# A change to a kernel

A Trainium2 kernel in raw Bass. Each change is traced through the code before it is run; then its result is given, and at the end why.

## The inputs

The reference program's inputs, by name, type and shape:

~~~text
L0_attn_x: float32 [16, 256, 128]
L0_attn_Wq: float32 [128, 128]
L0_attn_bq: float32 [128]
L0_attn_Wk: float32 [128, 128]
L0_attn_bk: float32 [128]
L0_attn_Wv: float32 [128, 128]
L0_attn_bv: float32 [128]
L0_attn_Wo: float32 [128, 128]
L0_attn_bo: float32 [128]
L0_ffn_wqkv: float32 [2, 128, 1536]
L0_ffn_q_scale: float32 [2, 64]
L0_ffn_k_scale: float32 [2, 64]
L0_ffn_wo: float32 [2, 512, 128]
L0_ffn_ln_g: float32 [2, 128]
L0_ffn_ln_b: float32 [2, 128]
L0_ffn_w1: float32 [2, 128, 682]
L0_ffn_b1: float32 [2, 682]
L0_ffn_w2: float32 [2, 341, 128]
L0_ffn_b2: float32 [2, 128]
~~~

## The kernel

This version passes the check below. Parts that the changes do not touch are left out, as marked.

~~~python
from contextlib import ExitStack
import numpy as np
import concourse.bass as bass
from concourse import mybir
F32 = mybir.dt.float32
F32R = mybir.dt.float32r
BF16 = mybir.dt.bfloat16
ALU = mybir.AluOpType
ACT = mybir.ActivationFunctionType
AX = mybir.AxisListType.X
# ... lines 11 to 17 stand in the diff
INNER = LOCAL_HEADS * LOCAL_D
HID = int(C * 4 * 2 / 3)
FULL_HEADS, FULL_D = 16, 8
PAD_D = 32
CHUNKS = INNER // P
HALF = C // 2
HID_ROWS = [min(P, HID - P * n) for n in range((HID + P - 1) // P)]
HC = len(HID_ROWS)
EPS = 1e-5
NORM_FLOOR = 1e-12
MASKED = -1e30
LOCAL_KEY0 = P - WINDOW
LOCAL_COLS = P + T - LOCAL_KEY0
# ... lines 31 to 37 stand in the diff
QKV_LAYER = {"enter": 0, "mid": 1, "from_full": 0}
def heads_of(phase):
# ... lines 40 to 109 stand in the diff
    kind = step[0]
    out = {
        "S": {"scores_ready": 1, "max_ready": 1, "probs_ready": 1},
        "N": {"vector_step": 1, "probs_scaled": 1},
        "T": {"probs_turned": 1, "turned_copied": 1},
# ... lines 115 to 122 stand in the diff
        "WOF": {"state_ready": 1},
        "XADD": {"x_ready": 1},
        "STATE": {"state_set": 1},
        "SPLIT": {"vector_step": 1, "split_ready": 1},
        "Q": {"squares_ready": 1, "squares_summed": 1, "rope_parts": 1, "vector_step": 1, "pool_step": 2, "rope_ready": 1},
        "VAL": {"values_ready": 1},
        "VALF": {"values_ready": 1},
        "R": {"qk_ready": 1},
        "QF": {"qk_ready": 1},
    }[kind].copy()
# ... lines 133 to 148 stand in the diff
    return {step: n for n, step in enumerate(x for x in ORDER if x[0] in kinds)}
HEAD_NO = numbered({"S"})
DENSE_NO = numbered(DENSE)
ROPE_NO = numbered({"Q"})
HEAD_AT = {n: step for step, n in HEAD_NO.items()}
V_BEFORE = {}
# ... lines 155 to 161 stand in the diff
    return HEAD_NO[("S",) + step[1:]]
def last_step(kinds, step):
    here = ORDER.index(step)
    for x in reversed(ORDER[:here]):
        if x[0] in kinds and x[1] == step[1]:
            return x
    raise ValueError(step)
def macaron(nc: bass.Bass, a, out):
    with ExitStack() as ctx:
        def sb(name, shape, dt=F32):
            return ctx.enter_context(nc.sbuf_tensor(name, shape, dt))
        def psum(name):
# ... lines 174 to 184 stand in the diff
        w1_lo = sb("w1_lo", [P, LAYERS, 2 * HID], F32R)
        wf_hi = sb("wf_hi", [P, 3, FULL_HEADS * PAD_D], F32R)
        wf_lo = sb("wf_lo", [P, 3, FULL_HEADS * PAD_D], F32R)
        wo = sb("wo", [P, LAYERS, CHUNKS, C])
        w2 = sb("w2", [P, LAYERS, HC, C])
        wof = sb("wof", [P, CHUNKS, C])
        lng = sb("lng", [P, LAYERS])
        lnb = sb("lnb", [P, LAYERS])
        b1 = sb("b1", [P, LAYERS, 2 * HC])
        b1f = sb("b1f", [P, LAYERS, 2 * HC])
# ... lines 195 to 243 stand in the diff
        w_loaded = sem("w_loaded")
        f_loaded = sem("f_loaded")
        x_loaded = [sem(f"x_loaded{s}") for s in range(STREAMS)]
        stored = [sem(f"stored{s}") for s in range(STREAMS)]
# ... lines 248 to 252 left out
        sems = {name: sem(name) for name in TOTAL}
        def need(eng, i, name, step, back=0):
            eng.wait_ge(sems[name], i * TOTAL[name] + (NTH[name][step] - back))
        block = ctx.enter_context(nc.Block())
# ... lines 257 to 263 stand in the diff
            at = P * (n % HC) + (HID if n >= HC else 0)
            return at, HID_ROWS[n % HC]
        @block.sync
        def _(sp):
            def load_x(n, s):
                sp.dma_start(x_in[s][:], x_dram[n, s]).then_inc(x_loaded[s], 16)
# ... lines 270 to 272 left out
            def load(dst, src):
                sp.dma_start(dst, src).then_inc(w_loaded, 16)
                return 1
            with nc.allow_non_contiguous_dma(reason="bias columns, once"):
# ... lines 277 to 283 stand in the diff
                for m, w in enumerate(("L0_attn_Wq", "L0_attn_Wk", "L0_attn_Wv")):
                    n += load(stagef[:, m], a[w])
                for l in range(LAYERS):
# ... lines 287 to 297 left out
                sp.wait_ge(pads_cleared, 1)
                m = 0
                for j in range(P // PAD_D):
                    rows = slice(PAD_D * j, PAD_D * j + FULL_D)
                    for b, name in enumerate(("L0_attn_bq", "L0_attn_bk", "L0_attn_bv")):
                        sp.dma_start(biasf[rows, b, :], a[name].rearrange("(c j d) -> j d c", j=4, d=FULL_D)[j]).then_inc(f_loaded, 16)
                        m += 1
                    sp.dma_start(wof[rows], a["L0_attn_Wo"].rearrange("(c j d) n -> j d c n", j=4, d=FULL_D)[j]).then_inc(f_loaded, 16)
                    m += 1
# ... lines 307 to 313 stand in the diff
                    load_x(i + 1, s)
                for s in range(STREAMS):
                    store(i, s)
# ... lines 317 to 323 stand in the diff
            nc.gpsimd.memset(biasf[:], 0.0)
            nc.gpsimd.memset(wof[:], 0.0).then_inc(pads_cleared, 1)
            nc.gpsimd.memset(ident[:], 0.0)
# ... lines 327 to 330 left out
            nc.gpsimd.memset(probs_local[:], 0.0).then_inc(cleared, 1)
            pool.wait_ge(cleared, 1)
            n = 1
            def select(t, base, step, chan, op, fill):
                nonlocal n
                nc.gpsimd.affine_select(out=t, in_=t, compare_op=op, fill=fill, base=base,
                                        pattern=[[step, t.shape[1]]], channel_multiplier=chan).then_inc(cleared, 1)
# ... lines 338 to 347 left out
            assert n == 1 + N_SELECTS
            def norm_scale(i, step):
                s = step[1]
# ... lines 351 to 363 stand in the diff
                                        roped_raw[:, u].rearrange("p (h d) -> p h d", d=LOCAL_D),
# ... lines 365 to 389 stand in the diff
            def copy_turned(i, step):
                g = head_no(step)
                need(act, i, "probs_turned", step)
# ... lines 393 to 396 left out
                nc.scalar.activation(turned[:, g % TURNED, 0:cols], ps_turned[g % 2][:, 0:cols],
                                     ACT.Copy).then_inc(sems["turned_copied"], 1)
            def copy_heads(i, step):
                s, ph, n = step[1:]
                need(act, i, "heads_summed", step)
                if is_full(ph):
                    c = n // 2
                    nc.scalar.activation(o_t[s][:, c], ps_heads[:, 0:T], ACT.Identity,
                                         bias=biasf[:, 2, c:c + 1]).then_inc(sems["heads_copied"], 1)
                else:
                    nc.scalar.activation(o_t[s][:, n], ps_heads[:, 0:T], ACT.Copy).then_inc(sems["heads_copied"], 1)
            def dense(i, step):
# ... lines 409 to 411 left out
                if kind == "STATE":
                    nc.scalar.activation(state[s][0:HALF, 0:T], bank[0:HALF, 0:T], ACT.Copy)
                    nc.scalar.activation(state[s][HALF:C, 1:T + 1], bank[HALF:C, 0:T], ACT.Copy).then_inc(sems["state_set"], 1)
                if kind == "LNT":
# ... lines 416 to 424 stand in the diff
                    dst = (q_t if n % 2 == 0 else k_t)[s]
                    nc.scalar.activation(dst[:, :, P * (n // 2):P * (n // 2 + 1)],
                                         bank[:].rearrange("p (c q) -> p c q", c=CHUNKS), ACT.Copy).then_inc(sems["qk_ready"], 1)
                if kind == "QF":
                    dst, scale = ((q_t, FULL_SCALE), (k_t, 1.0))[n // 2]
                    for m in range(2):
                        c = 2 * (n % 2) + m
                        last = nc.scalar.activation(dst[s][:, c], bank[:, T * m:T * (m + 1)], ACT.Identity,
                                                    bias=biasf[:, n // 2, c:c + 1], scale=scale)
# ... lines 434 to 451 stand in the diff
        def _(dve):
            links = [0]
            def link(ins):
                links[0] += 1
# ... lines 456 to 463 stand in the diff
            for l in range(LAYERS):
                nc.vector.tensor_copy(wqkv_hi[:, l], stage[:, l])
                nc.vector.tensor_scalar(scaled1[:, l], stage1[:, l], lng[:, l:l + 1], None, ALU.mult)
# ... lines 467 to 482 left out
            for l in range(LAYERS):
                for m in range(2 * HC):
                    rows = w1_cols(m)[1]
                    nc.vector.tensor_tensor(b1f[0:rows, l, m:m + 1], b1[0:rows, l, m:m + 1],
                                            ps_heads[0:rows, 2 * HC * l + m:2 * HC * l + m + 1], ALU.add)
            dve.wait_ge(f_loaded, 16 * N_FLOADS)
            nc.vector.tensor_scalar(biasf[:, 0], biasf[:, 0], FULL_SCALE, None, ALU.mult).then_inc(weights_ready, 1)
# ... lines 490 to 503 stand in the diff
                need(dve, i, "vector_step", step)
                nc.vector.tensor_scalar(probs[:, u, 0:P], probs[:, u, 0:P], prob_inv[:, u, 0:1], None, ALU.mult)
                nc.vector.tensor_scalar(probs[:, u, at:P + T], probs[:, u, at:P + T], prob_inv[:, u, 1:2], None,
                                        ALU.mult).then_inc(sems["probs_scaled"], 1)
            def layer_norm(i, step, source):
                s = step[1]
                for t in range(TILES):
                    last = nc.vector.bn_stats(bn[s][:, t], source[t])
                last.then_inc(sems["vector_step"], 1)
                need(dve, i, "vector_step", step, 1)
                nc.vector.memset(var_eps[s][:], 0.0)
                for t in range(TILES):
                    last = nc.vector.bn_aggr(mean_var[s][:, t], bn[s][:, t])
# ... lines 517 to 523 stand in the diff
                last.then_inc(sems["normed"], 1)
            def add_to_state(s, bank, dst, bias):
                for rows, at in ((slice(0, HALF), 0), (slice(HALF, C), 1)):
# ... lines 527 to 530 left out
                    else:
                        last = nc.vector.scalar_tensor_tensor(out=new, in0=bank[rows, 0:T], scalar=bias[rows], in1=old,
                                                              op0=ALU.add, op1=ALU.add)
                last.then_inc(sems["state_ready"], 1)
            def dense(i, step):
                kind, s, ph, n = step
                bank = ps_dense[DENSE_NO[step] % DENSE_BANKS] if kind in DENSE else None
# ... lines 538 to 548 stand in the diff
                    else:
                        need(dve, i, "state_ready", last_step({"W2"}, step))
                    nc.vector.tensor_copy(h_hi[s][:], state[s][:, 0:T]).then_inc(sems["vector_step"], 1)
                    need(dve, i, "vector_step", step)
                    nc.vector.tensor_tensor(h_lo[s][:], state[s][:, 0:T], h_hi[s][:].bitcast(F32),
                                            ALU.subtract).then_inc(sems["split_ready"], 1)
                elif kind == "LNT":
                    need(dve, i, "high_ready", step)
                    nc.vector.tensor_tensor(h_lo[s][:], bank[:, 0:T], h_hi[s][:].bitcast(F32),
                                            ALU.subtract).then_inc(sems["split_ready"], 1)
                elif kind == "Q":
# ... lines 560 to 568 stand in the diff
                                            bank[:].rearrange("p (h d) -> p h d", d=LOCAL_D),
                                            table[:, 0, m:m + 1].to_broadcast([P, LOCAL_HEADS, LOCAL_D]), ALU.mult)
                    need(dve, i, "vector_step", step)
                    nc.vector.tensor_scalar(sums_floor[:, u], sums[:, u], NORM_FLOOR * NORM_FLOOR, None,
                                            ALU.max).then_inc(sems["squares_summed"], 1)
                    hd = LOCAL_D // 2
                    for half in range(2):
                        dst, src = hd * half, hd * (1 - half)
                        last = nc.vector.tensor_tensor(
                            part_sin[:, u].rearrange("p (h d) -> p h d", d=LOCAL_D)[:, :, dst:dst + hd],
                            bank[:].rearrange("p (h d) -> p h d", d=LOCAL_D)[:, :, src:src + hd],
                            table[:, 1, m:m + 1, dst:dst + hd].to_broadcast([P, LOCAL_HEADS, hd]), ALU.mult)
                    last.then_inc(sems["rope_parts"], 1)
# ... lines 582 to 589 stand in the diff
                    if kind == "WO":
                        add_to_state(s, bank, None, None)
                    if kind == "LNH":
                        layer_norm(i, step, [bank[:, P * t:P * (t + 1)] for t in range(TILES)])
                    if kind == "W2":
                        l = DENSE_LAYER[what]
                        add_to_state(s, bank, y_t[s] if l == LAYERS - 1 else None, b2[:, l:l + 1])
# ... lines 597 to 616 stand in the diff
            pe.wait_ge(w_loaded, 16 * N_WLOADS)
            for l in range(LAYERS):
                for m in range(2 * HC):
                    at, rows = w1_cols(m)
                    last = nc.tensor.matmul(ps_heads[0:rows, 2 * HC * l + m:2 * HC * l + m + 1], stage1[:, l, at:at + rows],
                                            lnb[:, l:l + 1], start=True, stop=True)
            last.then_inc(fold_summed, 1)
            pe.wait_ge(weights_ready, 1)
            pe.wait_ge(cleared, 1 + N_SELECTS)
            def split_matmul(dst, hi, lo, w_hi, w_lo, moving_weights):
                for n, (h, w) in enumerate(((hi, w_hi), (lo, w_hi), (hi, w_lo))):
                    lhs, rhs = (h, w) if moving_weights else (w, h)
                    last = nc.tensor.matmul(dst, lhs, rhs, start=(n == 0), stop=(n == 2))
                return last
# ... lines 631 to 641 stand in the diff
                else:
                    cols, mask, per, rows, key0 = LOCAL_COLS, mask_local, 2, LOCAL_D, LOCAL_KEY0
                    at = LOCAL_D * (h % per)
                q, k = q_t[s][at:at + rows, h // per], k_t[s][at:at + rows, h // per]
                for part, tok, keys in ((slice(0, P), slice(0, P), slice(0, P)), (slice(P, cols), slice(P, T), slice(key0, T))):
                    nc.tensor.matmul(bank[:, part], ident_b[:], mask[:, part], start=True, stop=False)
                    last = nc.tensor.matmul(bank[:, part], q[:, tok], k[:, keys], start=False, stop=True)
# ... lines 649 to 655 stand in the diff
                if is_full(step[2]):
                    for n in range(3):
                        last = nc.tensor.transpose(bank[:, P * n:P * (n + 1)], probs_full[:, u, P * n:P * (n + 1)], ident[:])
# ... lines 659 to 662 left out
                last.then_inc(sems["probs_turned"], 1)
            def values(i, step):
# ... lines 665 to 682 left out
                last.then_inc(sems["heads_summed"], 1)
            def dense(i, step):
                kind, s, ph, n = step
                what = PHASES[ph][1]
                no = DENSE_NO[step]
# ... lines 688 to 693 stand in the diff
                    w = wof if kind == "WOF" else wo[:, DENSE_LAYER[what]]
                    for c in range(CHUNKS):
                        last = nc.tensor.matmul(bank[:, 0:T], w[:, c], o_t[s][:, c], start=(c == 0), stop=(c == CHUNKS - 1))
                if kind == "LNH":
                    need(pe, i, "state_ready", last_step({"WO"}, step))
# ... lines 699 to 705 stand in the diff
                    need(pe, i, "state_ready", last_step({"W2", "WOF"}, step))
                    for t in range(TILES):
                        last = nc.tensor.transpose(bank[:, P * t:P * (t + 1)], y_t[s][:, P * t:P * (t + 1)], ident[:])
# ... lines 709 to 711 left out
                if kind == "W1":
                    l = DENSE_LAYER[what]
                    for m, at0 in ((HC + n, 0), (n, T)):
                        at, rows = w1_cols(m)
                        last = split_matmul(bank[0:rows, at0:at0 + T], hi[:], lo[:], w1_hi[:, l, at:at + rows],
                                            w1_lo[:, l, at:at + rows], False)
                if kind == "W2":
# ... lines 719 to 725 stand in the diff
                    tok, cols = slice(P * t, P * (t + 1)), slice(INNER * m, INNER * (m + 1))
                    last = split_matmul(bank[:], hi[:, tok], lo[:, tok], wqkv_hi[:, l, cols], wqkv_lo[:, l, cols], True)
                if kind == "VALF":
                    tok = slice(P * n, P * (n + 1))
                    last = split_matmul(bank[:], hi[:, tok], lo[:, tok], wf_hi[:, 2], wf_lo[:, 2], True)
                if kind == "QF":
                    for m in range(2):
                        c = 2 * (n % 2) + m
                        cols = slice(P * c, P * (c + 1))
                        last = split_matmul(bank[:, T * m:T * (m + 1)], hi[:], lo[:], wf_hi[:, n // 2, cols],
# ... lines 736 to 742 stand in the diff
            with pe.Fori(0, ITERS) as i:
                for step in ORDER:
# ... lines 745 to 783 left out
~~~

## The check

Each version is built for the chip and then run in the instruction-level simulator with its race detector on. The run must end, and the outputs must be finite and agree with the reference within bounds. A version can fail by a data race, a semaphore race, a deadlock, NaN or inf, wrong values, a read of memory that it has not written, or a refusal by the build. The simulator fills memory that was never written with NaN and refuses most reads of bytes that still belong to an earlier tile. The race detector takes semaphore waits and drains, with what follows from them, as order. Queue order serves between TensorE's matmuls and transposes, except in the row-tile case below; on another engine it does not order a compute instruction's write after an earlier compute instruction's read, whatever the distance. It also counts as data races, when nothing orders them, two engines on one PSUM bank and 32-partition quadrant, reads included; two matmuls from different row tiles of one tiling mode into one bank and quadrant; and two Pool instructions in which different Q7 cores both read or both write the same 16 partitions, the cores being counted from each operand's start partition. A wait on an engine's compute instruction covers its earlier compute instructions. Most reads of SBUF or PSUM bytes last written under another tensor's name are refused, padding included.

## Change 1, to the kernel above

~~~diff
--- before.py
+++ after.py
@@ -11,7 +11,7 @@
 P = 128
 SEQS, T, C = 16, 256, 128
 TILES = T // P
-STREAMS = 2
+STREAMS = 4
 LAYERS = 2
 LOCAL_HEADS, LOCAL_D = 8, 64
 WINDOW = 64
@@ -31,7 +31,10 @@
 FULL_COLS = P + T
 FULL_SCALE = float(np.float32(1.0) / np.sqrt(np.float32(FULL_D)))
 DENSE_BANKS = 3
-TURNED = 4
+SCORE_BANKS = 2
+PROBS = 4
+TURNED = 6
+ROPES = 2
 PHASES = [("D", "enter"), ("A", 0), ("D", "mid"), ("A", 1), ("D", "to_full"), ("A", "full"),
           ("D", "from_full"), ("A", 0), ("D", "mid"), ("A", 1), ("D", "leave")]
 DENSE_LAYER = {"mid": 0, "to_full": 1, "leave": 1}
@@ -40,70 +43,82 @@
     return FULL_HEADS if PHASES[phase][1] == "full" else LOCAL_HEADS
 def is_full(phase):
     return PHASES[phase][1] == "full"
-def head_steps(s, ph):
-    n = heads_of(ph)
-    rounds = []
-    for k in range(n + 3):
-        r = []
-        if k < n:
-            r.append(("S", s, ph, k))
-        if k >= 3 and k % 2 == 1 and k - 2 < n + 1:
-            r.append(("V", s, ph, (k - 3) // 2))
-        if 1 <= k <= n:
-            r.append(("N", s, ph, k - 1))
-            r.append(("T", s, ph, k - 1))
-        if r:
-            rounds.append(r)
-    return rounds
-def dense_steps(s, ph):
+DEPTH = 2
+def dense_parts(s, ph):
     what = PHASES[ph][1]
-    st = []
+    front, back = [], []
     if what == "enter":
-        st += [("COPY", s, ph, 0)]
+        front += [("COPY", s, ph, 0)]
     if what in DENSE_LAYER:
-        st += [("WO", s, ph, 0), ("LNH", s, ph, 0), ("LNT", s, ph, 0)]
-        st += [("W1", s, ph, n) for n in range(HC)] + [("W2", s, ph, 0)]
+        front += [("WO", s, ph, 0), ("LNH", s, ph, 0), ("NORM", s, ph, 0), ("LNT", s, ph, 0)]
+        front += [("W1", s, ph, n) for n in range(HC)] + [("W2", s, ph, 0)]
     if what == "from_full":
-        st += [("WOF", s, ph, 0)]
+        front += [("WOF", s, ph, 0)]
     if what in ("to_full", "from_full", "leave"):
-        st += [("XADD", s, ph, 0)]
+        front += [("XADD", s, ph, 0)]
     if what in ("enter", "to_full", "from_full"):
-        st += [("LNX", s, ph, 0)]
+        front += [("LNX", s, ph, 0), ("NORM", s, ph, 1)]
     if what in ("enter", "from_full"):
-        st += [("STATE", s, ph, 0)]
+        front += [("STATE", s, ph, 0)]
     if what in QKV_LAYER:
-        st += [("SPLIT", s, ph, 0)]
-        st += [("Q", s, ph, 0), ("Q", s, ph, 1), ("VAL", s, ph, 0), ("Q", s, ph, 2), ("R", s, ph, 0),
-               ("Q", s, ph, 3), ("R", s, ph, 1), ("VAL", s, ph, 1), ("R", s, ph, 2), ("R", s, ph, 3)]
+        front += [("SPLIT", s, ph, 0)]
+        back += [("Q", s, ph, 0), ("Q", s, ph, 1), ("VAL", s, ph, 0), ("Q", s, ph, 2), ("R", s, ph, 0),
+                 ("Q", s, ph, 3), ("R", s, ph, 1), ("VAL", s, ph, 1), ("R", s, ph, 2), ("R", s, ph, 3)]
     if what == "to_full":
-        st += [("LNT", s, ph, 1)] + [("QF", s, ph, n) for n in range(4)]
-        st += [("VALF", s, ph, n) for n in range(TILES)]
-    return st
+        front += [("LNT", s, ph, 1)]
+        back += [("QF", s, ph, n) for n in range(4)] + [("VALF", s, ph, n) for n in range(TILES)]
+    return front, back
+SPAN = {"WO": 1.7, "LNH": 1.2, "NORM": 1.6, "LNT": 1.6, "W1": 0.0, "W2": 4.0, "WOF": 1.7, "XADD": 1.5,
+        "LNX": 0.5, "STATE": 1.5, "SPLIT": 0.8, "Q": 2.4, "VAL": 0.6, "R": 0.5, "QF": 0.7, "VALF": 0.7, "COPY": 0.5}
 def schedule():
-    order = []
-    for slot in range(len(PHASES) + STREAMS - 1):
-        heads, dense = [], []
-        for s in range(STREAMS):
-            ph = slot - s
-            if 0 <= ph < len(PHASES):
-                if PHASES[ph][0] == "A":
-                    heads += head_steps(s, ph)
-                else:
-                    dense += dense_steps(s, ph)
-        done = 0
-        for n, r in enumerate(heads):
-            upto = len(dense) * (n + 1) // len(heads)
-            order.append(r[0])
-            part = dense[done:upto]
-            done = upto
-            order += part[:1]
-            order += r[1:]
-            order += part[1:]
-        order += dense[done:]
-    return order
+    turns = [(s, ph) for ph in range(1, len(PHASES), 2) for s in range(STREAMS)]
+    first = [0]
+    for _, ph in turns:
+        first.append(first[-1] + heads_of(ph))
+    first += [first[-1] + LOCAL_HEADS * n for n in (1, 2, 3)]
+    placed = []
+    for (s, ph), r in zip(turns, first):
+        for h in range(heads_of(ph)):
+            placed += [(r + h, ("S", s, ph, h)), (r + h + 0.01, ("N", s, ph, h)), (r + h + DEPTH + 0.4, ("T", s, ph, h))]
+            if h % 2 == 1:
+                placed.append((r + h + DEPTH + 1.7, ("V", s, ph, h // 2)))
+    def spread(steps, start, end):
+        total = sum(SPAN[x[0]] for x in steps)
+        at = 0.0
+        for x in steps:
+            at += SPAN[x[0]]
+            placed.append((start + (end - start) * at / total, x))
+    for s in range(STREAMS):
+        for ph in range(0, len(PHASES), 2):
+            front, back = dense_parts(s, ph)
+            if ph == 0:
+                end = first[s] - 1
+                mid, start = end - LOCAL_HEADS, end - 2 * LOCAL_HEADS
+            else:
+                start, mid, end = (first[turns.index((s, ph - 1)) + n] + DEPTH + 2 for n in (1, 2, 3))
+            spread(front, start, mid - 0.1)
+            spread(back, mid, end - 0.1)
+    placed.sort(key=lambda x: x[0])
+    return [x[1] for x in placed]
+DENSE = {"WO", "LNH", "LNT", "W1", "W2", "WOF", "XADD", "STATE", "Q", "VAL", "R", "QF", "VALF"}
 ORDER = schedule()
 assert len(set(ORDER)) == len(ORDER)
-DENSE = {"WO", "LNH", "LNT", "W1", "W2", "WOF", "XADD", "STATE", "Q", "VAL", "R", "QF", "VALF"}
+LASTS = {"S": 0.75, "T": 0.33, "V": 0.5, "WO": 1.8, "W1": 0.64, "W2": 1.3, "WOF": 1.7, "LNH": 0.2, "LNT": 0.2, "XADD": 0.2,
+         "STATE": 0.2, "Q": 0.64, "VAL": 0.64, "VALF": 0.64, "QF": 0.64, "R": 0.43}
+ACT_LAG = {"S": 1.0, "T": 0.2, "V": 0.2, "STATE": 0.2, "LNT": 0.1, "Q": 0.2, "VAL": 0.3, "VALF": 0.3, "R": 0.2, "QF": 0.2,
+           "W1": 0.3}
+DVE_LAG = {"S": 0.1, "N": 2.6, "COPY": 0.0, "WO": 0.2, "LNH": 0.2, "LNX": 0.5, "NORM": 0.5, "LNT": 1.0, "W1": 3.0,
+           "W2": 0.2, "WOF": 0.2, "XADD": 0.2, "SPLIT": 0.6, "Q": 1.2}
+POOL_LAG = {"LNH": 0.0, "LNX": 0.0, "Q": 1.0}
+def in_turn(lag):
+    at, now = {}, 0.0
+    for step in ORDER:
+        now += LASTS.get(step[0], 0.0)
+        at[step] = now
+    for step in ORDER:
+        if step[0] == "W1":
+            at[step] = at[step[:3] + (HC - 1,)]
+    return sorted((x for x in ORDER if x[0] in lag), key=lambda x: at[x] + lag[x[0]])
 def group_done(step):
     return not is_full(step[2]) or step[3] % 2 == 1
 def emits(step):
@@ -115,8 +130,9 @@
         "V": {"heads_summed": 1, "heads_copied": int(kind == "V" and group_done(step))},
         "COPY": {"x_taken": 1},
         "WO": {"state_ready": 1},
-        "LNH": {"vector_step": 2, "var_ready": 1, "rstd_ready": 1, "normed": 1},
-        "LNX": {"vector_step": 2, "var_ready": 1, "rstd_ready": 1, "normed": 1},
+        "LNH": {"vector_step": 2, "var_ready": 1, "rstd_ready": 1},
+        "LNX": {"vector_step": 2, "var_ready": 1, "rstd_ready": 1},
+        "NORM": {"normed": 1},
         "LNT": {"high_ready": 1, "split_ready": 1},
         "W1": {"gelu_ready": 1, "hidden_ready": 1},
         "W2": {"state_ready": 1},
@@ -133,16 +149,27 @@
     if kind in DENSE:
         out["bank_filled"] = 1
     return out
-RELEASES = {"WO": "state_ready", "LNH": "normed", "LNT": "split_ready", "W1": "hidden_ready",
+RELEASES = {"WO": "state_ready", "NORM": "normed", "LNT": "split_ready", "W1": "hidden_ready",
             "W2": "state_ready", "WOF": "state_ready", "XADD": "x_ready", "STATE": "state_set",
             "Q": "rope_parts", "VAL": "values_ready", "VALF": "values_ready", "R": "qk_ready",
             "QF": "qk_ready"}
+ACT_ORDER = [x for x in in_turn(ACT_LAG) if x[0] != "V" or group_done(x)]
+DVE_ORDER = in_turn(DVE_LAG)
+POOL_ORDER = in_turn(POOL_LAG)
+ORDERS = ((ORDER, ("scores_ready", "probs_turned", "heads_summed", "bank_filled")),
+          (ACT_ORDER, ("probs_ready", "turned_copied", "heads_copied", "state_set", "high_ready", "squares_ready",
+                       "values_ready", "qk_ready", "gelu_ready")),
+          (DVE_ORDER, ("max_ready", "vector_step", "probs_scaled", "x_taken", "state_ready", "var_ready", "normed",
+                       "split_ready", "hidden_ready", "x_ready", "squares_summed", "rope_parts")),
+          (POOL_ORDER, ("rstd_ready", "pool_step", "rope_ready")))
 def tally():
     total, nth = {}, {}
-    for step in ORDER:
-        for name, n in emits(step).items():
-            total[name] = total.get(name, 0) + n
-            nth.setdefault(name, {})[step] = total[name]
+    for order, names in ORDERS:
+        for step in order:
+            for name, n in emits(step).items():
+                if name in names and n:
+                    total[name] = total.get(name, 0) + n
+                    nth.setdefault(name, {})[step] = total[name]
     return total, nth
 TOTAL, NTH = tally()
 def numbered(kinds):
@@ -155,7 +182,7 @@
 for _step in ORDER:
     if _step[0] == "V":
         V_BEFORE[_step] = next((x for x in reversed(ORDER[:ORDER.index(_step)]) if x[0] == "V" and group_done(x)), None)
-LAST = [x for x in ORDER if x[0] == "XADD"][-1]
+LAST = [x for x in DVE_ORDER if x[0] == "XADD"][-1]
 DENSE_AT = {n: step for step, n in DENSE_NO.items()}
 ROPE_AT = {n: step for step, n in ROPE_NO.items()}
 def head_no(step):
@@ -174,11 +201,6 @@
             return ctx.enter_context(nc.psum_tensor(name, [P, 512], F32))
         def sem(name):
             return ctx.enter_context(nc.semaphore(name))
-        stage = sb("stage", [P, LAYERS, 3 * INNER])
-        stage1 = sb("stage1", [P, LAYERS, 2 * HID])
-        scaled1 = sb("scaled1", [P, LAYERS, 2 * HID])
-        stagef = sb("stagef", [P, 3, C])
-        padded = sb("padded", [P, 3, FULL_HEADS, PAD_D])
         wqkv_hi = sb("wqkv_hi", [P, LAYERS, 3 * INNER], F32R)
         wqkv_lo = sb("wqkv_lo", [P, LAYERS, 3 * INNER], F32R)
         w1_hi = sb("w1_hi", [P, LAYERS, 2 * HID], F32R)
@@ -195,49 +217,56 @@
         b2 = sb("b2", [P, LAYERS])
         bof = sb("bof", [P, 1])
         biasf = sb("biasf", [P, 3, CHUNKS])
-        rope_in = sb("rope_in", [P, TILES, 2, 2, LOCAL_D])
-        qk_scale = sb("qk_scale", [P, 2, LAYERS, LOCAL_D])
         rope = sb("rope", [P, LAYERS, TILES, 2, 2, LOCAL_D])
         ident = sb("ident", [P, P])
         ident_b = sb("ident_b", [P, P], BF16)
         mask_local = sb("mask_local", [P, LOCAL_COLS], BF16)
         mask_full = sb("mask_full", [P, FULL_COLS], BF16)
         neg_half = sb("neg_half", [P, LOCAL_HEADS])
+        neg_max = sb("neg_max", [P, PROBS, TILES])
+        prob_sum = sb("prob_sum", [P, PROBS, TILES])
+        prob_inv = sb("prob_inv", [P, PROBS, TILES])
+        probs_local = sb("probs_local", [P, PROBS, P + T])
         def per_stream(name, shape, dt=F32):
             return [sb(f"{name}{s}", shape, dt) for s in range(STREAMS)]
         x_in = per_stream("x_in", [P, TILES, C])
         x_sb = per_stream("x_sb", [P, TILES, C])
-        x_out = per_stream("x_out", [P, TILES, C])
         state = per_stream("state", [P, T + 1])
         y_t = per_stream("y_t", [P, T])
-        h_hi = per_stream("h_hi", [P, T], F32R)
-        h_lo = per_stream("h_lo", [P, T], F32R)
+        with ExitStack() as setup:
+            def staged(name, shape):
+                return setup.enter_context(nc.sbuf_tensor(name, shape, F32))
+            stage = staged("stage", [P, LAYERS, 3 * INNER])
+            stage1 = staged("stage1", [P, LAYERS, 2 * HID])
+            scaled1 = staged("scaled1", [P, LAYERS, 2 * HID])
+            stagef = staged("stagef", [P, 3, C])
+            padded = staged("padded", [P, 3, FULL_HEADS, PAD_D])
+            rope_in = staged("rope_in", [P, TILES, 2, 2, LOCAL_D])
+            qk_scale = staged("qk_scale", [P, 2, LAYERS, LOCAL_D])
         normal = per_stream("normal", [P, TILES, C])
         bn = per_stream("bn", [P, TILES, 6])
         mean_var = per_stream("mean_var", [P, TILES, 2])
         var_eps = per_stream("var_eps", [P, TILES])
         rstd = per_stream("rstd", [P, TILES])
         q_t = per_stream("q_t", [P, CHUNKS, T])
+        o_t = q_t
         k_t = per_stream("k_t", [P, CHUNKS, T])
         val = per_stream("val", [P, TILES, INNER])
-        o_t = per_stream("o_t", [P, CHUNKS, T])
-        gelu = per_stream("gelu", [P, HC, T])
-        hidden = per_stream("hidden", [P, HC, T])
-        squares = sb("squares", [P, 2, INNER])
-        sums = sb("sums", [P, 2, LOCAL_HEADS])
-        sums_floor = sb("sums_floor", [P, 2, LOCAL_HEADS])
-        rnorm = sb("rnorm", [P, 2, LOCAL_HEADS])
-        part_cos = sb("part_cos", [P, 2, INNER])
-        part_sin = sb("part_sin", [P, 2, INNER])
-        roped_raw = sb("roped_raw", [P, 2, INNER])
-        roped = sb("roped", [P, 2, INNER])
-        neg_max = sb("neg_max", [P, 2, TILES])
-        prob_sum = sb("prob_sum", [P, 2, TILES])
-        prob_inv = sb("prob_inv", [P, 2, TILES])
-        probs_local = sb("probs_local", [P, 2, P + T])
-        probs_full = sb("probs_full", [P, 2, P + T])
+        h_hi = [sb(f"h_hi{n}", [P, T], F32R) for n in range(2)] * (STREAMS // 2)
+        h_lo = [sb(f"h_lo{n}", [P, T], F32R) for n in range(2)] * (STREAMS // 2)
+        gelu = sb("gelu", [P, HC, T])
+        hidden = sb("hidden", [P, HC, T])
+        squares = sb("squares", [P, ROPES, INNER])
+        sums = sb("sums", [P, ROPES, LOCAL_HEADS])
+        sums_floor = sb("sums_floor", [P, ROPES, LOCAL_HEADS])
+        rnorm = sb("rnorm", [P, ROPES, LOCAL_HEADS])
+        part_cos = sb("part_cos", [P, ROPES, INNER])
+        part_sin = sb("part_sin", [P, ROPES, INNER])
+        roped_raw = part_cos
+        roped = sb("roped", [P, ROPES, INNER])
+        probs_full = sb("probs_full", [P, PROBS, P + T])
         turned = sb("turned", [P, TURNED, P + T])
-        ps_scores = [psum(f"ps_scores{n}") for n in range(2)]
+        ps_scores = [psum(f"ps_scores{n}") for n in range(SCORE_BANKS)]
         ps_turned = [psum(f"ps_turned{n}") for n in range(2)]
         ps_heads = psum("ps_heads")
         ps_dense = [psum(f"ps_dense{n}") for n in range(DENSE_BANKS)]
@@ -257,7 +286,7 @@
         x_dram = a["L0_attn_x"].rearrange("(n s) (t p) c -> n s p t c", s=STREAMS, p=P)
         out_dram = out.rearrange("(n s) (t p) c -> n s p t c", s=STREAMS, p=P)
         ITERS = SEQS // STREAMS
-        N_WLOADS = 1 + 2 * LAYERS + 3 + LAYERS * (3 + 2 * HC) + 4
+        N_WLOADS = 3 + 2 * LAYERS + 3 + LAYERS * (3 + 2 * HC) + 4
         N_FLOADS = 4 * P // PAD_D
         N_SELECTS = 8
         def w1_cols(n):
@@ -277,7 +306,7 @@
                 n += load(rope_in[:], a["rope"].rearrange("(t p) a b d -> p t a b d", p=P))
                 for m, name in enumerate(("L0_ffn_q_scale", "L0_ffn_k_scale")):
                     src = a[name].rearrange("(o l) d -> o l d", o=1).to_broadcast([P, LAYERS, LOCAL_D])
-                    sp.dma_start(qk_scale[:, m], src).then_inc(stored[m], 16)
+                    n += load(qk_scale[:, m], src)
                 for l in range(LAYERS):
                     n += load(stage[:, l], a["L0_ffn_wqkv"][l])
                     n += load(stage1[:, l], a["L0_ffn_w1"][l])
@@ -307,7 +336,7 @@
                 assert m == N_FLOADS
             def store(i, s):
                 need(sp, i, "x_ready", ("XADD", s, len(PHASES) - 1, 0))
-                sp.dma_start(out_dram[i, s], x_out[s][:]).then_inc(stored[s], 16)
+                sp.dma_start(out_dram[i, s], x_sb[s][:]).then_inc(stored[s], 16)
             with sp.Fori(0, ITERS - 1) as i:
                 for s in range(STREAMS):
                     need(sp, i, "x_taken", ("COPY", s, 0, 0))
@@ -317,7 +346,7 @@
             for s in range(STREAMS):
                 store(ITERS - 1, s)
             for s in range(STREAMS):
-                sp.wait_ge(stored[s], 16 * (ITERS + 1))
+                sp.wait_ge(stored[s], 16 * ITERS)
         @block.gpsimd
         def _(pool):
             nc.gpsimd.memset(padded[:], 0.0)
@@ -351,13 +380,13 @@
                 need(pool, i, "var_ready", step)
                 nc.gpsimd.tensor_tensor(rstd[s][:], var_eps[s][:], neg_half[:, 0:TILES], ALU.pow).then_inc(sems["rstd_ready"], 1)
             def rope_join(i, step):
-                u = ROPE_NO[step] % 2
+                u = ROPE_NO[step] % ROPES
                 need(pool, i, "squares_summed", step)
                 nc.gpsimd.tensor_tensor(rnorm[:, u], sums_floor[:, u], neg_half[:], ALU.pow).then_inc(sems["pool_step"], 1)
                 need(pool, i, "rope_parts", step)
                 nc.gpsimd.tensor_tensor(roped_raw[:, u], part_cos[:, u], part_sin[:, u], ALU.add).then_inc(sems["pool_step"], 1)
-                if ROPE_NO[step] >= 2:
-                    before = ROPE_AT[ROPE_NO[step] - 2]
+                if ROPE_NO[step] >= ROPES:
+                    before = ROPE_AT[ROPE_NO[step] - ROPES]
                     need(pool, i, "bank_filled", ("R",) + before[1:])
                 need(pool, i, "pool_step", step)
                 nc.gpsimd.tensor_tensor(roped[:, u].rearrange("p (h d) -> p h d", d=LOCAL_D),
@@ -365,25 +394,25 @@
                                         rnorm[:, u].rearrange("p (h o) -> p h o", o=1).to_broadcast([P, LOCAL_HEADS, LOCAL_D]),
                                         ALU.mult).then_inc(sems["rope_ready"], 1)
             with pool.Fori(0, ITERS) as i:
-                for step in ORDER:
-                    if step[0] in ("LNH", "LNX"):
-                        norm_scale(i, step)
+                for step in POOL_ORDER:
                     if step[0] == "Q":
                         rope_join(i, step)
+                    else:
+                        norm_scale(i, step)
                 need(pool, i, "x_ready", LAST)
         @block.scalar
         def _(act):
             def exp_scores(i, step):
                 s, ph = step[1:3]
                 g = HEAD_NO[step]
-                u = g % 2
+                u, bank = g % PROBS, ps_scores[g % SCORE_BANKS]
                 need(act, i, "max_ready", step)
-                if g >= 2:
-                    need(act, i, "probs_turned", ("T",) + HEAD_AT[g - 2][1:])
+                if g >= PROBS:
+                    need(act, i, "probs_turned", ("T",) + HEAD_AT[g - PROBS][1:])
                 probs, at = (probs_full, P) if is_full(ph) else (probs_local, P + LOCAL_KEY0)
                 cols = FULL_COLS if is_full(ph) else LOCAL_COLS
-                for t, (dst, src) in enumerate(((probs[:, u, 0:P], ps_scores[u][:, 0:P]),
-                                                (probs[:, u, at:P + T], ps_scores[u][:, P:cols]))):
+                for t, (dst, src) in enumerate(((probs[:, u, 0:P], bank[:, 0:P]),
+                                                (probs[:, u, at:P + T], bank[:, P:cols]))):
                     last = nc.scalar.activation(dst, src, ACT.Exp, bias=neg_max[:, u, t:t + 1],
                                                 accum_out=prob_sum[:, u, t:t + 1])
                 last.then_inc(sems["probs_ready"], 1)
@@ -416,9 +445,9 @@
                     nc.scalar.activation(h_hi[s][:], bank[:, 0:T], ACT.Copy).then_inc(sems["high_ready"], 1)
                 if kind == "Q":
                     u = ROPE_NO[step]
-                    if u >= 2:
-                        need(act, i, "squares_summed", ROPE_AT[u - 2])
-                    nc.scalar.activation(squares[:, u % 2], bank[:], ACT.Square).then_inc(sems["squares_ready"], 1)
+                    if u >= ROPES:
+                        need(act, i, "squares_summed", ROPE_AT[u - ROPES])
+                    nc.scalar.activation(squares[:, u % ROPES], bank[:], ACT.Square).then_inc(sems["squares_ready"], 1)
                 if kind in ("VAL", "VALF"):
                     nc.scalar.activation(val[s][:, n], bank[:], ACT.Copy).then_inc(sems["values_ready"], 1)
                 if kind == "R":
@@ -434,18 +463,18 @@
                     last.then_inc(sems["qk_ready"], 1)
                 if kind == "W1":
                     l, rows = DENSE_LAYER[PHASES[ph][1]], HID_ROWS[n]
-                    nc.scalar.activation(gelu[s][0:rows, n], bank[0:rows, 0:T], ACT.Gelu,
+                    nc.scalar.activation(gelu[0:rows, n], bank[0:rows, 0:T], ACT.Gelu,
                                          bias=b1f[0:rows, l, HC + n:HC + n + 1]).then_inc(sems["gelu_ready"], 1)
             act.wait_ge(weights_ready, 1)
             with act.Fori(0, ITERS) as i:
-                for step in ORDER:
+                for step in ACT_ORDER:
                     if step[0] == "S":
                         exp_scores(i, step)
-                    if step[0] == "T":
+                    elif step[0] == "T":
                         copy_turned(i, step)
-                    if step[0] == "V" and group_done(step):
+                    elif step[0] == "V":
                         copy_heads(i, step)
-                    if step[0] in ("STATE", "LNT", "Q", "VAL", "VALF", "R", "QF", "W1"):
+                    else:
                         dense(i, step)
                 need(act, i, "x_ready", LAST)
         @block.vector
@@ -456,8 +485,6 @@
                 ins.then_inc(setup_step, 1)
                 dve.wait_ge(setup_step, links[0])
             dve.wait_ge(w_loaded, 16 * N_WLOADS)
-            for s in range(STREAMS):
-                dve.wait_ge(stored[s], 16)
             dve.wait_ge(pads_cleared, 1)
             for s in range(STREAMS):
                 nc.vector.memset(state[s][HALF:C, 0:1], 0.0)
@@ -490,14 +517,15 @@
             dve.wait_ge(weights_ready, 1)
             dve.wait_ge(cleared, 1 + N_SELECTS)
             def row_max(i, step):
-                u = HEAD_NO[step] % 2
+                g = HEAD_NO[step]
+                u, bank = g % PROBS, ps_scores[g % SCORE_BANKS]
                 cols = FULL_COLS if is_full(step[2]) else LOCAL_COLS
                 need(dve, i, "scores_ready", step)
-                nc.vector.tensor_reduce(neg_max[:, u, 0:1], ps_scores[u][:, 0:P], AX, ALU.max, negate=True)
-                nc.vector.tensor_reduce(neg_max[:, u, 1:2], ps_scores[u][:, P:cols], AX, ALU.max,
+                nc.vector.tensor_reduce(neg_max[:, u, 0:1], bank[:, 0:P], AX, ALU.max, negate=True)
+                nc.vector.tensor_reduce(neg_max[:, u, 1:2], bank[:, P:cols], AX, ALU.max,
                                         negate=True).then_inc(sems["max_ready"], 1)
             def scale_probs(i, step):
-                u = head_no(step) % 2
+                u = head_no(step) % PROBS
                 probs, at = (probs_full, P) if is_full(step[2]) else (probs_local, P + LOCAL_KEY0)
                 need(dve, i, "probs_ready", ("S",) + step[1:])
                 nc.vector.reciprocal(prob_inv[:, u], prob_sum[:, u]).then_inc(sems["vector_step"], 1)
@@ -517,7 +545,9 @@
                 last.then_inc(sems["vector_step"], 1)
                 need(dve, i, "vector_step", step)
                 nc.vector.tensor_scalar(var_eps[s][:], mean_var[s][:, :, 1], EPS, None, ALU.add).then_inc(sems["var_ready"], 1)
-                need(dve, i, "rstd_ready", step)
+            def normalise(i, step, source):
+                s = step[1]
+                need(dve, i, "rstd_ready", last_step({"LNH", "LNX"}, step))
                 for t in range(TILES):
                     last = nc.vector.tensor_scalar(normal[s][:, t], source[t], mean_var[s][:, t, 0:1], rstd[s][:, t:t + 1],
                                                    ALU.subtract, ALU.mult)
@@ -538,11 +568,19 @@
                 what = PHASES[ph][1]
                 if kind == "COPY":
                     dve.wait_ge(x_loaded[s], i * 16 + 16)
+                    dve.wait_ge(stored[s], i * 16)
                     nc.vector.tensor_copy(x_sb[s][:], x_in[s][:]).then_inc(sems["x_taken"], 1)
                 elif kind == "LNX":
                     before = last_step({"XADD", "COPY"}, step)
                     need(dve, i, "x_taken" if before[0] == "COPY" else "x_ready", before)
                     layer_norm(i, step, [x_sb[s][:, t] for t in range(TILES)])
+                elif kind == "NORM":
+                    before = last_step({"LNH", "LNX"}, step)
+                    if before[0] == "LNH":
+                        bank = ps_dense[DENSE_NO[before] % DENSE_BANKS]
+                        normalise(i, step, [bank[:, P * t:P * (t + 1)] for t in range(TILES)])
+                    else:
+                        normalise(i, step, [x_sb[s][:, t] for t in range(TILES)])
                 elif kind == "SPLIT":
                     if last_step({"STATE", "W2"}, step)[0] == "STATE":
                         need(dve, i, "state_set", last_step({"STATE"}, step))
@@ -560,9 +598,9 @@
                     u, t, m = ROPE_NO[step], n // 2, n % 2
                     table = rope[:, QKV_LAYER[what], t]
                     need(dve, i, "squares_ready", step)
-                    if u >= 2:
-                        need(dve, i, "rope_ready", ROPE_AT[u - 2])
-                    u %= 2
+                    if u >= ROPES:
+                        need(dve, i, "rope_ready", ROPE_AT[u - ROPES])
+                    u %= ROPES
                     nc.vector.tensor_reduce(sums[:, u], squares[:, u].rearrange("p (h d) -> p h d", d=LOCAL_D), AX,
                                             ALU.add).then_inc(sems["vector_step"], 1)
                     nc.vector.tensor_tensor(part_cos[:, u].rearrange("p (h d) -> p h d", d=LOCAL_D),
@@ -582,8 +620,8 @@
                 elif kind == "W1":
                     l, rows = DENSE_LAYER[what], HID_ROWS[n]
                     need(dve, i, "gelu_ready", step)
-                    nc.vector.scalar_tensor_tensor(out=hidden[s][0:rows, n], in0=bank[0:rows, T:2 * T],
-                                                   scalar=b1f[0:rows, l, n:n + 1], in1=gelu[s][0:rows, n],
+                    nc.vector.scalar_tensor_tensor(out=hidden[0:rows, n], in0=bank[0:rows, T:2 * T],
+                                                   scalar=b1f[0:rows, l, n:n + 1], in1=gelu[0:rows, n],
                                                    op0=ALU.add, op1=ALU.mult).then_inc(sems["hidden_ready"], 1)
                 else:
                     need(dve, i, "bank_filled", step)
@@ -597,20 +635,17 @@
                     if kind == "WOF":
                         nc.vector.tensor_scalar(y_t[s][:], bank[:, 0:T], bof[:, 0:1], None, ALU.add).then_inc(sems["state_ready"], 1)
                     if kind == "XADD":
-                        if what == "leave":
-                            dve.wait_ge(stored[s], i * 16 + 16)
-                        dst = x_out if what == "leave" else x_sb
-                        nc.vector.scalar_tensor_tensor(out=dst[s][:].rearrange("p t c -> p (t c)"), in0=bank[:, 0:T],
+                        nc.vector.scalar_tensor_tensor(out=x_sb[s][:].rearrange("p t c -> p (t c)"), in0=bank[:, 0:T],
                                                        scalar=1.0 if what == "from_full" else 0.5,
                                                        in1=x_sb[s][:].rearrange("p t c -> p (t c)"),
                                                        op0=ALU.mult, op1=ALU.add).then_inc(sems["x_ready"], 1)
             with dve.Fori(0, ITERS) as i:
-                for step in ORDER:
+                for step in DVE_ORDER:
                     if step[0] == "S":
                         row_max(i, step)
                     elif step[0] == "N":
                         scale_probs(i, step)
-                    elif step[0] in ("COPY", "LNX", "SPLIT") or (step[0] in DENSE and step[0] not in ("STATE", "VAL", "VALF", "R", "QF")):
+                    else:
                         dense(i, step)
         @block.tensor
         def _(pe):
@@ -631,11 +666,11 @@
             def scores(i, step):
                 _, s, ph, h = step
                 g = HEAD_NO[step]
-                bank = ps_scores[g % 2]
+                bank = ps_scores[g % SCORE_BANKS]
                 if h == 0:
                     need(pe, i, "qk_ready", last_step({"R", "QF"}, step))
-                if g >= 2:
-                    need(pe, i, "probs_ready", HEAD_AT[g - 2])
+                if g >= SCORE_BANKS:
+                    need(pe, i, "probs_ready", HEAD_AT[g - SCORE_BANKS])
                 if is_full(ph):
                     cols, mask, per, rows, key0 = FULL_COLS, mask_full, P // PAD_D, FULL_D, 0
                     at = PAD_D * (h % per)
@@ -649,7 +684,7 @@
                 last.then_inc(sems["scores_ready"], 1)
             def turn(i, step):
                 g = head_no(step)
-                bank, u = ps_turned[g % 2], g % 2
+                bank, u = ps_turned[g % 2], g % PROBS
                 if g >= 2:
                     need(pe, i, "turned_copied", ("T",) + HEAD_AT[g - 2][1:])
                 need(pe, i, "probs_scaled", ("N",) + step[1:])
@@ -688,6 +723,8 @@
                 bank = ps_dense[no % DENSE_BANKS]
                 if no >= DENSE_BANKS:
                     before = DENSE_AT[no - DENSE_BANKS]
+                    if before[0] == "LNH":
+                        before = ("NORM",) + before[1:]
                     need(pe, i, RELEASES[before[0]], before)
                 if kind in ("WO", "WOF"):
                     need(pe, i, "heads_copied", last_step({"V"}, step))
@@ -699,7 +736,7 @@
                     for t in range(TILES):
                         last = nc.tensor.transpose(bank[:, P * t:P * (t + 1)], state[s][:, P * t:P * (t + 1)], ident[:])
                 if kind in ("LNT", "STATE"):
-                    need(pe, i, "normed", last_step({"LNH", "LNX"}, step))
+                    need(pe, i, "normed", last_step({"NORM"}, step))
                     for t in range(TILES):
                         last = nc.tensor.transpose(bank[:, P * t:P * (t + 1)], normal[s][:, t], ident[:])
                 if kind == "XADD":
@@ -719,7 +756,7 @@
                     need(pe, i, "hidden_ready", last_step({"W1"}, step))
                     l = DENSE_LAYER[what]
                     for c, rows in enumerate(HID_ROWS):
-                        last = nc.tensor.matmul(bank[:, 0:T], w2[0:rows, l, c], hidden[s][0:rows, c], start=(c == 0), stop=(c == HC - 1))
+                        last = nc.tensor.matmul(bank[:, 0:T], w2[0:rows, l, c], hidden[0:rows, c], start=(c == 0), stop=(c == HC - 1))
                 if kind in ("Q", "VAL"):
                     l = QKV_LAYER[what]
                     t, m = (n // 2, n % 2) if kind == "Q" else (n, 2)
@@ -736,7 +773,7 @@
                                             wf_lo[:, n // 2, cols], False)
                 if kind == "R":
                     need(pe, i, "rope_ready", ("Q",) + step[1:])
-                    u = ROPE_NO[("Q",) + step[1:]] % 2
+                    u = ROPE_NO[("Q",) + step[1:]] % ROPES
                     for c in range(CHUNKS):
                         last = nc.tensor.transpose(bank[:, P * c:P * (c + 1)], roped[:, u, P * c:P * (c + 1)], ident[:])
                 last.then_inc(sems["bank_filled"], 1)
~~~

### Trace

1. Hunks in order.
- Constants: `STREAMS` 2→4, `TURNED` 4→6, new `SCORE_BANKS = 2`, `PROBS = 4`, `ROPES = 2`.
- Scheduler: `ORDER` is built from positions. `ACT_ORDER`, `DVE_ORDER` and `POOL_ORDER` are sorted by an estimated time plus a lag. Layer norm splits into LNH/LNX and NORM.
- `tally`: each semaphore counts in its producer's order. `LAST` comes from `DVE_ORDER`.
- SBUF: staging tensors sit in an inner `ExitStack`; `o_t = q_t`, `roped_raw = part_cos`; `h_hi`/`h_lo` are shared by s and s+2; `gelu`/`hidden` are single; `x_out` is gone.
- DMA: the `qk_scale` loads move to `w_loaded`, `N_WLOADS` gains 2, final wait `16 * ITERS`.
- Engines: rotation by `PROBS`, `SCORE_BANKS`, `ROPES`; each engine walks its own order; a dense bank used by LNH is released by NORM.

2. Space. HID = 341, HC = 3. The weights, constants, `probs_local`, `x_in`, `x_sb`, `state` and `y_t` come to about 86 KB per partition. The staging (33952 bytes) is released, and `normal` through `turned` take about 96 KB. The total is about 182 KB, well under the roughly 208 KiB the Trainium skill gives as usable in its SBUF page. PSUM is 2+2+1+3 = 8 banks. Both fit.

3. Can the reused staging bytes be overwritten while setup still reads them? `normal`, `bn`, `q_t` and part of `k_t` lie there. The last setup readers are DVE and PE. PE's fold matmul ends in `fold_summed`. The printed `weights_ready` increment follows the DVE add that reads `ps_heads`, and both ACT and DVE pass `weights_ready` before their loops. The wait between `fold_summed` and that add is among lines not printed. New tensors are written before being read: `bn_stats` fills `bn`, and R/QF fill all four chunks of `q_t` and `k_t`. No fault is visible there.

4. Does `o_t = q_t` overwrite queries too early? Local: chunk n is read only by S of heads 2n and 2n+1. `copy_heads` waits `heads_summed` of V n, which PE issues after both. Full: chunk c serves heads 4c..4c+3, and only odd n copies. Safe. The next write by R follows `bank_filled`, after PE's WO.

5. Does sharing `h_hi` between s and s+2 collide? Front window of turn n is [first[n+1]+4, first[n+2]+3.9] and its back ends at first[n+3]+3.9, where the front of turn n+2 begins. An awkward pair is s=2 enter, back [7, 14.9], against s=0 mid, front [12, 19.9]. The latter's LNT lies at 12 + 7.9·6.1/10.9 = 16.4, after 14.9. Its write waits for PE's later `bank_filled`, so Q and VAL have read.

6. `x_sb` as the output: COPY waits `stored[s]` ≥ 16·i and exactly i stores precede it; at i=0 it passes at once. `N_WLOADS` grows by the two `qk_scale` loads. `neg_max` slot g%4: row_max(g) waits `scores_ready`, and PE's S(g) waited `probs_ready` of g−2, which covers exp(g−4). `roped_raw` over `part_cos`: DVE waits `rope_ready` of u−2 before rewriting. All closed.

7. Do the separate engine orders agree with the dependencies? Take N first: its DVE key is at[S]+2.6, while T(g) lies 2.4 rounds on. A round costs at least 0.75+0.33, with 0.5 for V every second round, so steps after T(g) have keys near at[S]+3 or more. N comes first, as needed.

8. Next W1 against W2. DVE's W1 produces `hidden_ready`. PE's W2 has `need(pe, i, "hidden_ready", last_step({"W1"}, step))`. DVE's W2 has `need(dve, i, "bank_filled", step)`. So DVE must take W1 before W2 in `DVE_ORDER`. With A = at[last W1], all three W1 get key A + 3.0. W2 adds `"W2": 1.3` and lag 0.2, so its key is A + 1.5 plus the PE time of whatever lies between them in `ORDER`. At least 1.5 must lie between.

9. Middle trip: a mid front has W1 at start+4.42 and W2 at start+7.32. That gap of 2.9 rounds of heads is about 3.8 of PE time. W2's key is about A+5.3, so W1 comes first. For s=2 leave, front [188, 195.9], T190, V, T191 and V still lie between: 0.33+0.5+0.33+0.5 = 1.66. W2's key is A+3.16, still after A+3.0, narrowly.

10. Last trip: s=3, ph=10. Turn 19 has r = 184, `first[20]` = 192, `first[21]` = 200. The front runs from 196 to 203.9. The spans sum to 1.7+1.2+1.6+1.6+0+4.0+1.5 = 11.6. W1 ×3 lies at 196+7.9·6.1/11.6 = 200.15, and W2 at 196+7.9·10.1/11.6 = 202.88. What lies between? The last T is at 191+2.4 = 193.4 and the last V at 191+3.7 = 194.7. The front of s=2 ends at 195.9. A leave phase has an empty `back`. Nothing lies between.

11. So at[W2] = A + 1.3. Its key is A + 1.5, XADD's is A + 0.2 + 1.5 = A + 1.7, and the three W1 keys are A + 3.0. `sorted` puts W2 and XADD of ("…", 3, 10) before the three W1. Does a special case rescue this? The `at` adjustment only raises each W1 to the last W1's time; nothing clamps the keys to dependencies, and `DVE_ORDER` is walked literally.

12. In iteration 0 DVE reaches `dense` for ("W2",3,10,0) and waits for its `bank_filled`. PE waits for a `hidden_ready` count that DVE's W1 steps supply. Counts in `NTH` follow `DVE_ORDER`; the needed value is the iteration's last W1, and no other step increments `hidden_ready`. DVE stands in front of those instructions for ever.

13. Weighing: no race was found in the printed lines before this point, and the hidden `turned` lines cannot be judged. The cycle DVE W2 → PE W2 → DVE W1, queued behind DVE W2, holds on every schedule at the end of the first iteration. The forecast is a deadlock.

Verdict before the run: it deadlocks (chance of passing: 3 in 100).

### Result

The version deadlocked.

~~~text
DeadlockException: Deadlock detected!
simulate(): machine quiescent with 10 timeline(s) still parked — deadlock:
  Core 0: DVE waits for PE, PE waits for DVE.
  The program has branches, so an instruction said to be still to come may never run.
  Core 0: DVE is stuck at I-5083 (TensorReduce, kernel.py:524): scores_ready (Sem116) is 15 and must be >= 16. PE I-9013 (Matmult, kernel.py:683) adds 1 on each pass of its loop, and PE is stuck in that loop at I-9385; 191 more instructions would add to it.
  Core 0: PE is stuck at I-9385 (EventSemaphore, just before kernel.py:778): normed (Sem131) is 4 and must be >= 5. DVE I-4631 (TensorScalarPtr, kernel.py:552) adds 1 on each pass of its loop, and DVE is stuck in that loop at I-5083; 27 more instructions would add to it.
  Core 0: SP is stuck at I-14323 (FusedRegOps, just before kernel.py:339): x_ready (Sem139) is 0 and must be >= 9. DVE I-5972 (TensorScalarPtr, kernel.py:638) would add 1, but comes 527 instructions after I-5083, where DVE is stuck; 11 more instructions would add to it.
  Core 0: ACT is stuck at I-1524 (Activation, kernel.py:455): bank_filled (Sem115
~~~

## Trying a fix

DVE is parked in `row_max` at `scores_ready` 16, head 15. PE is parked before line 778, the `R` transpose, at `normed` 5: four NORMs belong to the enter phases, the fifth to s=0, ph=2. `spread` puts that LNH at 14.10, then `VAL` 14.28, `R` 14.59 and 14.90 of s=2, NORM only at 15.26. The third dense step after LNH reuses its bank, which NORM now releases; PE waits there before S 15, which DVE takes before NORM. Splitting NORM from LNH set this off. Step 11's W2 before W1 is the same slip, later. The repair here seats NORM beside LNH and derives engine orders from the waits; moving one step leaves the others. The hidden waits of V, W1 and Q are likely those listed. The message's ACT line is cut.

~~~diff
--- before.py
+++ after.py
@@ -69,6 +69,6 @@
         back += [("QF", s, ph, n) for n in range(4)] + [("VALF", s, ph, n) for n in range(TILES)]
     return front, back
-SPAN = {"WO": 1.7, "LNH": 1.2, "NORM": 1.6, "LNT": 1.6, "W1": 0.0, "W2": 4.0, "WOF": 1.7, "XADD": 1.5,
-        "LNX": 0.5, "STATE": 1.5, "SPLIT": 0.8, "Q": 2.4, "VAL": 0.6, "R": 0.5, "QF": 0.7, "VALF": 0.7, "COPY": 0.5}
+SPAN = {"WO": 1.7, "LNH": 1.2, "NORM": 0.0, "LNT": 3.2, "W1": 0.0, "W2": 4.0, "WOF": 1.7, "XADD": 1.5,
+        "LNX": 0.5, "STATE": 3.1, "SPLIT": 0.8, "Q": 2.4, "VAL": 0.6, "R": 0.5, "QF": 0.7, "VALF": 0.7, "COPY": 0.5}
 def schedule():
     turns = [(s, ph) for ph in range(1, len(PHASES), 2) for s in range(STREAMS)]
@@ -108,16 +108,90 @@
 ACT_LAG = {"S": 1.0, "T": 0.2, "V": 0.2, "STATE": 0.2, "LNT": 0.1, "Q": 0.2, "VAL": 0.3, "VALF": 0.3, "R": 0.2, "QF": 0.2,
            "W1": 0.3}
-DVE_LAG = {"S": 0.1, "N": 2.6, "COPY": 0.0, "WO": 0.2, "LNH": 0.2, "LNX": 0.5, "NORM": 0.5, "LNT": 1.0, "W1": 3.0,
+DVE_LAG = {"S": 0.1, "N": 2.6, "COPY": 0.0, "WO": 0.2, "LNH": 0.2, "LNX": 0.5, "NORM": 1.5, "LNT": 1.0, "W1": 3.0,
            "W2": 0.2, "WOF": 0.2, "XADD": 0.2, "SPLIT": 0.6, "Q": 1.2}
 POOL_LAG = {"LNH": 0.0, "LNX": 0.0, "Q": 1.0}
-def in_turn(lag):
-    at, now = {}, 0.0
+LAGS = {"act": ACT_LAG, "dve": DVE_LAG, "pool": POOL_LAG}
+WAITS = {
+    ("pe", "WO"): [("act", "V")], ("pe", "WOF"): [("act", "V")],
+    ("pe", "LNH"): [("dve", "WO")],
+    ("pe", "LNT"): [("dve", "NORM")], ("pe", "STATE"): [("dve", "NORM")],
+    ("pe", "XADD"): [("dve", "W2"), ("dve", "WOF")],
+    ("pe", "W1"): [("dve", "LNT")], ("pe", "W2"): [("dve", "W1")],
+    ("pe", "Q"): [("dve", "SPLIT")], ("pe", "VAL"): [("dve", "SPLIT")],
+    ("pe", "QF"): [("dve", "LNT")], ("pe", "VALF"): [("dve", "LNT")],
+    ("pe", "S"): [("act", "R"), ("act", "QF")],
+    ("pe", "V"): [("act", "T"), ("act", "VAL"), ("act", "VALF")],
+    ("act", "S"): [("dve", "S")],
+    ("dve", "N"): [("act", "S")],
+    ("dve", "LNT"): [("act", "LNT")], ("dve", "W1"): [("act", "W1")], ("dve", "Q"): [("act", "Q")],
+    ("dve", "LNX"): [("dve", "XADD"), ("dve", "COPY")],
+    ("dve", "NORM"): [("pool", "LNH"), ("pool", "LNX")],
+    ("dve", "SPLIT"): [("act", "STATE"), ("dve", "W2")],
+    ("pool", "LNH"): [("dve", "LNH")], ("pool", "LNX"): [("dve", "LNX")], ("pool", "Q"): [("dve", "Q")],
+}
+def engine_times():
+    edges, last, seen, banks = {}, {}, {}, []
+    def after(op, before, gap=0.01):
+        edges.setdefault(op, []).append((before, gap))
     for step in ORDER:
-        now += LASTS.get(step[0], 0.0)
-        at[step] = now
-    for step in ORDER:
-        if step[0] == "W1":
-            at[step] = at[step[:3] + (HC - 1,)]
-    return sorted((x for x in ORDER if x[0] in lag), key=lambda x: at[x] + lag[x[0]])
+        kind, s = step[:2]
+        last[kind, s] = step
+        same = seen.setdefault(kind, [])
+        for eng in ("pe", "act", "dve", "pool"):
+            op = (eng, step)
+            if eng != "pe":
+                if kind not in LAGS[eng]:
+                    continue
+                base = step[:3] + (HC - 1,) if kind == "W1" else step
+                after(op, ("pe", base), LAGS[eng][kind])
+                if same:
+                    after(op, (eng, same[-1]), 0.0)
+            for other, k in WAITS.get((eng, kind), ()):
+                if (k, s) in last:
+                    after(op, (other, last[k, s]))
+        pe = ("pe", step)
+        if kind in DENSE:
+            if len(banks) >= DENSE_BANKS:
+                before = banks[-DENSE_BANKS]
+                if before[0] == "LNH":
+                    before = ("NORM",) + before[1:]
+                after(pe, ("dve" if before[0] in DVE_LAG else "act", before))
+            banks.append(step)
+        if kind == "S" and len(same) >= SCORE_BANKS:
+            after(pe, ("act", same[-SCORE_BANKS]))
+        if kind == "T":
+            after(pe, ("dve", ("N",) + step[1:]))
+            if len(same) >= 2:
+                after(pe, ("act", same[-2]))
+        if kind == "V" and same:
+            after(pe, ("act", same[-1]))
+        if kind == "R":
+            after(pe, ("pool", ("Q",) + step[1:]))
+        if kind == "Q" and len(same) >= ROPES:
+            before = same[-ROPES]
+            after(("act", step), ("dve", before))
+            after(("dve", step), ("pool", before))
+            after(("pool", step), ("pe", ("R",) + before[1:]))
+        same.append(step)
+    at = {}
+    for _ in range(4 * len(ORDER)):
+        now, changed = 0.0, False
+        for step in ORDER:
+            for eng in ("pe", "act", "dve", "pool"):
+                if eng != "pe" and step[0] not in LAGS[eng]:
+                    continue
+                op = (eng, step)
+                v = max([at.get(b, 0.0) + gap for b, gap in edges.get(op, ())], default=0.0)
+                if eng == "pe":
+                    v = now = max(now, v) + LASTS.get(step[0], 0.0)
+                if at.get(op) != v:
+                    at[op] = v
+                    changed = True
+        if not changed:
+            return at
+    raise ValueError("the step order closes a cycle")
+ENGINE_AT = engine_times()
+def in_turn(eng):
+    return sorted((x for x in ORDER if x[0] in LAGS[eng]), key=lambda x: ENGINE_AT[eng, x])
 def group_done(step):
     return not is_full(step[2]) or step[3] % 2 == 1
@@ -154,7 +228,7 @@
             "Q": "rope_parts", "VAL": "values_ready", "VALF": "values_ready", "R": "qk_ready",
             "QF": "qk_ready"}
-ACT_ORDER = [x for x in in_turn(ACT_LAG) if x[0] != "V" or group_done(x)]
-DVE_ORDER = in_turn(DVE_LAG)
-POOL_ORDER = in_turn(POOL_LAG)
+ACT_ORDER = [x for x in in_turn("act") if x[0] != "V" or group_done(x)]
+DVE_ORDER = in_turn("dve")
+POOL_ORDER = in_turn("pool")
 ORDERS = ((ORDER, ("scores_ready", "probs_turned", "heads_summed", "bank_filled")),
           (ACT_ORDER, ("probs_ready", "turned_copied", "heads_copied", "state_set", "high_ready", "squares_ready",
~~~

NORM now sits beside its LNH while the other positions stay. Each engine's key exceeds the key of everything listed that it waits for, so neither NORM against S 15 nor W1 against W2 can close a cycle; a cycle in `ORDER` would raise `ValueError`. Space and semaphore totals are unchanged. The risks are a wait in left-out lines that the table lacks, and a data race or aliasing refusal in the shared tensors that the deadlock hid. Chance of passing: 66 in 100.

The patched version passed the check.

The run confirms that both deadlocks are gone from the simulated program; the patched version was not run on a chip. The patch cures the fault: it adds no wait to the kernel and changes only the orders of the ACT, DVE and Pool queues, with the counts that follow from them. The order of PE's steps stays, since NORM is no PE step and the other positions are kept. The table's entries for PE's V, and those of W1, QF and VALF on LNT and of Q and VAL on SPLIT, were guesses at left-out lines. The cost is NORM's separate place in `ORDER`. No run tried the NORM move or the table alone.

## Why change 1 failed

The deciding rule, from the code, is that a queue stops at its unmet wait, so the freeing step must stand on its engine before anything that needs later work of the waiter. In the failing `DVE_ORDER` the keys of NORM and S 15 share one `at`, since only N lies between, and lags 0.5 and 0.1 decide. `ORDER` itself already puts NORM after that S and PE's R before it, so this cycle would close even if every engine walked `ORDER`; in that it differs from W2 before W1, which comes from the lags alone. Before the change, LNH normalised inside itself and every engine walked one `ORDER`. A chip would hang too: the Trainium skill's hang page names unsatisfiable semaphore waits.

The trace in hindsight. The trace reached the outcome by a wrong cause. Steps 8 to 11 found a different cycle, and its arithmetic recounts correctly (W1 keys A+3.0, W2 A+1.5). It stands at the end of the iteration, and the failing run stopped before it.

Step 12: "In iteration 0 DVE reaches `dense` for ("W2",3,10,0)" is false, because DVE stops at S of g=15. Step 13 repeats this with "holds on every schedule at the end of the first iteration".

Step 7 tested N only. Step 1 noted that NORM releases LNH's bank, but no step followed that wait.

The patched version lacks the second cycle too: PE's W2 time is put after the DVE key of the last W1, so DVE's W2 key follows it.

The hidden lines of step 13 were not fully settled by the failing run. The patched version keeps them and passed the check.

To carry over. When a step that frees a bank is split off or moved, list the bank's next user in the PE order. Then check that the freeing step precedes, on its own engine, every step that needs the PE work of that user or of anything behind it. Where engines get orders of their own, the same check is due for every wait between two queues, through other engines too.
